# A change to a kernel

A Trainium2 kernel in Tile for eight cores. Each change is traced through the code before it is run; then its result is given, and at the end why.

## The inputs

From the reference program:

~~~python
kernel_name = 'mk_macaron_d1_jaxref_r4_ecf8da'
~~~

The reference program's inputs, by name, type and shape, before any split over the cores:

~~~text
L0_attn_x: bfloat16 [2, 1024, 512]
L0_attn_w_q: bfloat16 [512, 512]
L0_attn_w_k: bfloat16 [512, 512]
L0_attn_w_v: bfloat16 [512, 512]
L0_attn_w_o: bfloat16 [512, 512]
L0_ffn_weight: bfloat16 [512, 512]
L0_ffn_bias: bfloat16 [512]
L0_ffn_ln_gamma: bfloat16 [512]
L0_ffn_ln_beta: bfloat16 [512]
~~~

## The kernel

This version passes the check below. Parts that the changes do not touch are left out, as marked.

~~~python
import numpy as np
import ml_dtypes
import concourse.bass as bass
import concourse.tile as tile
from concourse import mybir
from concourse.libnrt import ArmIdentity
from concourse.kernels.custom_comms.operand import get_peer_info
BF = mybir.dt.bfloat16
F32 = mybir.dt.float32
I16 = mybir.dt.int16
I32 = mybir.dt.int32
AF = mybir.ActivationFunctionType
AL = mybir.AluOpType
AX = mybir.AxisListType
ET = mybir.EngineType
SHIFT = 35.0
L_LO = 1e-25
L_HI = 1e33
SCALE = float(1.0 / np.sqrt(32.0))
def input_shard_spec():
    heads = (("core_b", "hbm"), None)
    return {
        "L0_attn_x": ("core_a", None, None),
        "L0_attn_w_q": heads,
        "L0_attn_w_k": heads,
        "L0_attn_w_v": heads,
    }
def _constants():
    ident = np.eye(128, dtype=np.float32)
# ... lines 30 to 39 left out
    cos = np.tile(np.cos(emb).T, (4, 1))
    sin = np.tile(np.sin(emb).T, (4, 1))
# ... lines 42 to 46 left out
_BY = {}
for _k in range(128):
    _a = ArmIdentity(_k, n=128)
    _BY[_a.logical] = _a
def _peer(arm, r):
    dst = _BY[arm.logical - arm.logical % 8 + r].pa
    return get_peer_info(arm.pa, dst)
def kernel(tc, ins, outs):
# ... lines 55 to 67 left out
    ):
        gat = [cp.tile([128, 4, 4, 128], BF, name=f"gat{t}") for t in range(2)]
        PW = [128, 64, 64]
        crecv = [cp.tile([128, 4, PW[p]], BF, name=f"crecv{p}") for p in range(3)]
        yrecv = [cp.tile([PW[p], 8, 512], BF, name=f"yrecv{p}") for p in range(3)]
        frecv = cp.tile([1, 8, 16], F32, name="frecv")
        crecv_x = cp.tile([128, 4, 256], BF, name="crecv_x")
        yrecv_x = cp.tile([128, 8, 2, 512], BF, name="yrecv_x")
# ... lines 76 to 80 left out
        ) as cc:
            g_sem, c_sem, y_sem = cc.sems[0:2], cc.sems[2:5], (cc.sems[5:7], cc.sems[7:9], cc.sems[9:11])
            f_sem, cx_sem, yx_sem = cc.sems[11], cc.sems[12], cc.sems[13:15]
            def group_send(jobs, with_flag=False):
                total, ftotal = set(), set()
                for arm in tc.SwitchCoreId([ET.Pool], n=128):
                    me = arm.logical % 8
                    g = me // 4 * 4
                    for dst_of, src_of, sem, _ in jobs:
                        inc = 0
                        for d in (1, 2, 3, 0):
                            r = g + (me % 4 + d) % 4
                            info = _peer(arm, r)
                            cc.remote_dma(
                                dst_of(me % 4), src_of(r % 4), remote_sem=sem,
                                pid=info.peer_pid, routing_id=info.peer_routing_id,
                                dma_engine_mask=info.peer_dma_mask,
                            )
                            inc += bin(info.peer_dma_mask).count("1")
                        total.add(inc)
                    if with_flag:
                        finc = 0
                        for r in range(8):
                            info = _peer(arm, r)
                            cc.remote_dma(
                                frecv[:, me, :], flag[:], remote_sem=f_sem, pid=info.peer_pid,
                                routing_id=info.peer_routing_id, dma_engine_mask=info.peer_dma_mask,
                            )
                            finc += bin(_peer(_BY[arm.logical - me + r], me).peer_dma_mask).count("1")
                        ftotal.add(finc)
                assert len(total) == 1, total
                inc = total.pop()
                for k, (_, _, sem, bufs) in enumerate(jobs):
                    cc.wait_inc(sem, inc, acquire=bufs, expected_ns=2200)
                if with_flag:
                    assert len(ftotal) == 1, ftotal
                    cc.wait_inc(f_sem, ftotal.pop(), acquire=[frecv[:]], expected_ns=2200)
            region = tc.manual_schedule(engines={ET.PE, ET.Activation, ET.DVE})
            region.__enter__()
            wf = wp.tile([128, 4, 512], BF, name="wf")
            wv_ = ins["L0_ffn_weight"].rearrange("(o p) f -> p o f", p=128)
            cst = cp.tile([128, 256], BF, name="cst")
            nc.scalar.dma_start(out=wf[:, 0:2, :], in_=wv_[:, 0:2, :])
            nc.scalar.dma_start(out=cst[:], in_=cst_d[:, :])
            nc.scalar.dma_start(out=wf[:, 2:4, :], in_=wv_[:, 2:4, :])
            nc.scalar.preload_act_table_set("natural_log_exp_and_others")
            xs = cp.tile([128, 2, 512], BF, name="xs")
            j = pid % 4
            nc.sync.dma_start(out=xs[:, 0, :], in_=x_d[bass.ds(j * 128, 128), :])
            nc.sync.dma_start(out=xs[0:64, 1, :], in_=x_d[bass.ds(j * 64 + 512, 64), :])
            nc.sync.dma_start(out=xs[64:128, 1, :], in_=x_d[bass.ds(j * 64 + 768, 64), :])
            gb = cp.tile([8, 128], BF, name="gb")
            nc.sync.dma_start(out=gb[0:4, :], in_=ins["L0_ffn_ln_gamma"].rearrange("(a p) -> a p", p=128))
            nc.sync.dma_start(out=gb[4:8, :], in_=ins["L0_ffn_ln_beta"].rearrange("(a p) -> a p", p=128))
            brow0 = cp.tile([1, 512], BF, name="brow0")
            nc.sync.dma_start(out=brow0[:], in_=ins["L0_ffn_bias"].rearrange("(a p) -> a p", a=1))
            wqkv = wp.tile([128, 3, 512], BF, name="wqkv")
            for i, n in enumerate(("L0_attn_w_k", "L0_attn_w_q", "L0_attn_w_v")):
                nc.sync.dma_start(out=wqkv[:, i, :], in_=ins[n][:, :])
            trig = cp.tile([128, 2, 1024], F32, name="trig")
            tv = trig_d[:, :].rearrange("p (a t) -> p a t", a=2)
            for c in range(2):
                nc.sync.dma_start(out=trig[:, :, 512 * c : 512 * c + 512], in_=tv[:, :, 512 * c : 512 * c + 512])
            wo = wp.tile([128, 4, 512], BF, name="wo")
            nc.sync.dma_start(out=wo[:], in_=ins["L0_attn_w_o"].rearrange("(o p) f -> p o f", p=128))
            ident = cst[:, 0:128]
            rot = cst[:, 128:256]
            ones_f = cp.tile([128, 128], F32, name="ones_f")
            nc.vector.memset(ones_f[:], 1.0)
            ones_b = cp.tile([128, 128], BF, name="ones_b")
            nc.vector.memset(ones_b[:], 1.0)
            warm = cp.tile([128, 512], BF, name="warm_rhs")
            nc.vector.memset(warm[:], 0.0)
            eps2 = cp.tile([128, 1], F32, name="eps2")
            nc.vector.memset(eps2[:], 1e-10)
            eps1 = cp.tile([128, 1], F32, name="eps1")
            nc.vector.memset(eps1[:], 1e-5)
            nshift = cp.tile([128, 1], F32, name="nshift")
            nc.vector.memset(nshift[:], -SHIFT)
            mrow = cp.tile([128, 2, 128], BF, name="mrow")
            nc.gpsimd.memset(mrow[:], 0.0)
            nc.gpsimd.memset(mrow[:, 0, 64:128], 1.0)
            nc.gpsimd.memset(mrow[:, 1, 0:64], -1.0e30)
            vaug = cp.tile([128, 8, 4, 33], BF, name="vaug")
            nc.gpsimd.memset(vaug[:, :, :, 32:33], 1.0)
            def ln_stats(src, scale, eps):
                n = src.shape[0]
                st = sp.tile([n, 6], F32, name="st", tag=f"st{n}")
                mv = sp.tile([n, 2], F32, name="mv", tag=f"mv{n}")
                nc.vector.bn_stats(st[:], src)
                nc.vector.bn_aggr(mv[:], st[:])
                return rstd(mv, scale, eps)
            def rstd(mv, scale, eps):
                n = mv.shape[0]
                lnv = sp.tile([n, 1], F32, name="lnv", tag=f"lnv{n}")
                rs = sp.tile([n, 1], F32, name="rs", tag=f"rs{n}")
                nc.scalar.activation(lnv[:], mv[:, 1:2], AF.Ln, bias=eps[0:n], scale=scale)
                nc.scalar.activation(rs[:], lnv[:], AF.Exp, scale=-0.5)
                return mv, rs
            def dummy(n, tag="big"):
                d_ps = pp.tile([128, 512], F32, name="warm", tag=tag)
                for _ in range(n):
                    nc.tensor.matmul(d_ps[:], ones_b[:], warm[:], start=True, stop=True)
            def normed(src, mv, rs, tag):
                n = src.shape[0]
                xn = wk.tile([n, 512], BF, name="xn", tag=f"{tag}{n}", bufs=2)
                nc.vector.tensor_scalar(
                    out=xn[:], in0=src, scalar1=mv[:, 0:1], scalar2=rs[:], op0=AL.subtract, op1=AL.mult
                )
                return xn
            def transposed(xn, tag="m"):
                n = xn.shape[0]
                ps = pp.tile([128, 4, n], BF, name="t_ps", tag=tag)
                for ft in range(4):
                    nc.tensor.transpose(ps[:, ft, :], xn[:, ft * 128 : ft * 128 + 128], ident[0:n, 0:n])
                return ps
            asum = cp.tile([128, 3], F32, name="asum")
            junk = [wk.tile([128, 1024], BF, name=f"junk{i}", tag=f"junk{i}", bufs=1) for i in range(2)]
            wt_ps = []
            def w_transposes(os_):
                for o in os_:
                    for ft in range(4):
                        nc.tensor.transpose(
                            wt_ps[ft // 2][:, ft % 2, o * 128 : o * 128 + 128],
                            wf[:, o, ft * 128 : ft * 128 + 128], ident,
                        )
            def xt_evac(xt_ps):
                xt = wk.tile([128, 4, 128], BF, name="xt", tag="xt", bufs=2)
                for ft in range(4):
                    nc.scalar.activation(
                        xt[:, ft, :], xt_ps[:, ft, :], AF.Identity, scale=gcol[:, ft : ft + 1],
                        bias=gcol[:, 4 + ft : 5 + ft],
                    )
                return xt
            def ffn1(t, xt):
                for ft in range(4):
                    nc.tensor.matmul(ys[t][:], xt[:, ft, :], wt[:, ft, :], start=False, stop=(ft == 3))
            wti = wp.tile([128, 4, 512], I16, name="wti")
            wt = wp.tile([128, 4, 512], BF, name="wt")
            wtg = wp.tile([128, 4, 512], BF, name="wtg")
            wT = wp.tile([128, 3, 4, 128], BF, name="wT")
            wR = wp.tile([128, 2, 4, 128], BF, name="wR")
            x1 = cp.tile([128, 2, 512], BF, name="x1")
            xn2t = [cp.tile([128, 4, 128], BF, name=f"xn2t{t}") for t in range(2)]
            g_job = [
                (lambda s, t=t: gat[t][:, s], lambda r, t=t: xn2t[t][:], g_sem[t], [gat[t][:]]) for t in range(2)
            ]
            def rotated(i):
                src = wT[:, i].rearrange("p f (h a k) -> p (f h) a k", a=2, k=16)
                dst = wR[:, i].rearrange("p f (h a k) -> p (f h) a k", a=2, k=16)
                nc.vector.tensor_scalar(
                    out=dst[:, :, 0, :], in0=src[:, :, 1, :], scalar1=-1.0, scalar2=None, op0=AL.mult
                )
                nc.vector.tensor_copy(dst[:, :, 1, :], src[:, :, 0, :])
            dummy(6)
            wt_ps += [pp.tile([128, 2, 512], BF, name="wt_ps", tag="big") for _ in range(2)]
            nc.scalar.activation(
                junk[0][:], wf[:, 0:2, :].rearrange("p a f -> p (a f)"), AF.Abs, accum_out=asum[:, 0:1]
            )
            w_transposes((0, 1))
            nc.scalar.activation(junk[1][:, 0:512], wf[:, 2, :], AF.Abs, accum_out=asum[:, 1:2])
            nc.vector.tensor_reduce(
                out=asum[:, 2:3], in_=wf[:, 3, :], axis=AX.X, op=AL.add, apply_absolute_value=True
            )
            mv0, rs0 = ln_stats(xs[:, 0, :], 1.0 + 1e-5, eps2)
            w_transposes((2, 3))
            tot = pp.tile([128, 4], F32, name="tot", tag="m")
            nc.tensor.matmul(tot[:, 0:3], ones_f[:], asum[:], start=True, stop=True)
            winv = cp.tile([128, 3], F32, name="winv")
            nc.vector.tensor_reduce(out=winv[:, 2:3], in_=tot[:, 0:3], axis=AX.X, op=AL.add)
            nc.vector.tensor_scalar(
                out=winv[:, 0:1], in0=winv[:, 2:3], scalar1=float(1.0 / (512 * 512)), scalar2=1e-5,
                op0=AL.mult, op1=AL.add,
            )
            nc.vector.reciprocal(winv[:, 1:2], winv[:, 0:1])
            gb_ps = pp.tile([128, 8], BF, name="gb_ps", tag="m")
            nc.tensor.transpose(gb_ps[:], gb[:], cst[0:8, 0:8])
            ys = [pp.tile([128, 512], F32, name="y", tag="o") for _ in range(2)]
            nc.tensor.matmul(ys[0][:], ident, xs[:, 0, :], start=True, stop=False)
            dummy(2, "m")
            for ft in range(2, 4):
                nc.scalar.activation(wti[:, ft, :], wt_ps[1][:, ft % 2, :], AF.Copy, scale=winv[:, 1:2])
            xn = normed(xs[:, 0, :], mv0, rs0, "xn")
            gcol = cp.tile([128, 8], F32, name="gcol")
            nc.vector.tensor_scalar(out=gcol[:], in0=gb_ps[:], scalar1=0.5, scalar2=None, op0=AL.mult)
            for ft in range(2):
                nc.vector.tensor_scalar(
                    out=wti[:, ft, :], in0=wt_ps[0][:, ft, :], scalar1=winv[:, 1:2], scalar2=None, op0=AL.mult,
                )
            xt_ps = transposed(xn)
            dummy(4, "m")
            for ft in range(4):
                nc.vector.tensor_scalar(
                    out=wt[:, ft, :], in0=wti[:, ft, :], scalar1=-1.0, scalar2=1.0, op0=AL.max, op1=AL.min
                )
            brow = cp.tile([1, 512], BF, name="brow")
            nc.vector.tensor_scalar(out=brow[:], in0=brow0[:], scalar1=0.5, scalar2=None, op0=AL.mult)
            xt = xt_evac(xt_ps)
            w_ps = [transposed(wqkv[:, i, :], "big") for i in range(2)]
            nc.tensor.matmul(ys[1][:], ident, xs[:, 1, :], start=True, stop=False)
            dummy(1, "m")
            ffn1_0 = [
                nc.tensor.matmul(ys[0][:], xt[:, ft, :], wt[:, ft, :], start=False, stop=False) for ft in range(4)
            ]
            nc.tensor.matmul(ys[0][:], ones_b[0:1, :], brow[:], start=False, stop=True)
            nc.tensor.matmul(ys[1][:], ones_b[0:1, :], brow[:], start=False, stop=False)
            mv1, rs1 = ln_stats(xs[:, 1, :], 1.0 + 1e-5, eps2)
            nc.scalar.copy(wT[:, 0], w_ps[0][:])
            mv2, rs2 = ln_stats(ys[0][:], 1.0, eps1)
            xn = normed(xs[:, 1, :], mv1, rs1, "xn")
            dummy(4, "m")
            xt_ps = transposed(xn)
            xt = xt_evac(xt_ps)
            w_psv = transposed(wqkv[:, 2, :], "m")
            rotated(0)
            xn2 = normed(ys[0][:], mv2, rs2, "xn2")
            dummy(2, "big")
            xt2_ps = transposed(xn2)
            nc.vector.tensor_copy(xn2t[0][:], xt2_ps[:])
            group_send(g_job[0:1])
            nc.scalar.copy(wT[:, 1], w_ps[1][:])
            ffn1(1, xt)
            nc.scalar.copy(wT[:, 2], w_psv[:])
            rotated(1)
            for ft in range(4):
                nc.vector.tensor_scalar(
                    out=wtg[:, ft, :], in0=wt[:, ft, :], scalar1=gcol[:, ft : ft + 1], scalar2=None, op0=AL.mult
                )
            nc.scalar.copy(x1[:, 0, :], ys[0][:])
            mv3, rs3 = ln_stats(ys[1][:], 1.0, eps1)
            woT = wp.tile([128, 4, 512], BF, name="woT")
            brow2 = cp.tile([1, 2, 512], BF, name="brow2")
            for half in range(2):
                w_ps = pp.tile([128, 2, 512], BF, name="wo_ps", tag="big")
                for o in range(4):
                    for f in range(2):
                        ft = 2 * half + f
                        nc.tensor.transpose(
                            w_ps[:, f, o * 128 : o * 128 + 128], wo[:, o, ft * 128 : ft * 128 + 128], ident
                        )
                nc.scalar.copy(woT[:, 2 * half : 2 * half + 2, :], w_ps[:])
            bcol = cp.tile([128, 4], BF, name="bcol")
            nc.vector.tensor_copy(bcol[:], gcol[:, 4:8])
            b_ps = pp.tile([1, 512], F32, name="b_ps", tag="m")
            nc.tensor.matmul(b_ps[:], ones_b[0:1, 0:1], brow[:], start=True, stop=False)
            for ft in range(4):
                nc.tensor.matmul(b_ps[:], bcol[:, ft : ft + 1], wt[:, ft, :], start=False, stop=(ft == 3))
            xn2 = normed(ys[1][:], mv3, rs3, "xn2")
            xt2_ps = transposed(xn2)
            nc.vector.tensor_copy(xn2t[1][:], xt2_ps[:])
            group_send(g_job[1:2])
            nc.scalar.copy(x1[:, 1, :], ys[1][:])
            nc.vector.tensor_copy(brow2[:, 0, :], b_ps[:])
            nc.vector.tensor_tensor(out=brow2[:, 1, :], in0=b_ps[:], in1=brow2[:, 0, :], op=AL.subtract)
            qk = [cp.tile([128, 1024], BF, name="kT"), cp.tile([128, 1024], BF, name="qT")]
            kT, qT = qk
            pend = {}
            def proj(which, g):
                ps = pp.tile([128, 2, 256], F32, name="pj", tag="m" if g else "big")
                for a, w in enumerate((wT,) if g else (wT, wR)):
                    for ft in range(4):
                        if g < 2:
                            tok = gat[0][:, 2 * g : 2 * g + 2, ft, :]
                        else:
                            tok = gat[1][:, :, ft, 64 * (g - 2) : 64 * (g - 2) + 64]
                        nc.tensor.matmul(ps[:, a, :], w[:, which, ft, :], tok, start=(ft == 0), stop=(ft == 3))
                if g:
                    sb = wk.tile([128, 256], BF, name="pj_sb", tag="pj_sb")
                    if g == 1:
                        nc.scalar.copy(sb[:], ps[:, 0, :])
                    else:
                        nc.vector.tensor_copy(sb[:], ps[:, 0, :])
                    pend[which, g] = (ps, sb)
                else:
                    pend[which, g] = (ps, None)
            def rope(which, g):
                ps, sb = pend.pop((which, g))
                cs = slice(256 * g, 256 * g + 256)
                if sb is not None:
                    nc.tensor.matmul(ps[:, 1, :], rot, sb[:], start=True, stop=True)
                tmp = wk.tile([128, 2, 256], F32, name="tmp", tag="tmp")
                nc.vector.tensor_tensor(out=tmp[:], in0=ps[:, 0:2, :], in1=trig[:, :, cs], op=AL.mult)
                eng = nc.gpsimd if which == 0 else nc.vector
                eng.tensor_tensor(out=qk[which][:, cs], in0=tmp[:, 0, :], in1=tmp[:, 1, :], op=AL.add)
            def vproj(g):
                ps = pp.tile([128, 2, 128], F32, name="vps", tag="m")
                for k in range(2):
                    for ft in range(4):
                        if g < 2:
                            nc.tensor.matmul(
                                ps[:, k, :], gat[0][:, 2 * g + k, ft, :], wT[:, 2, ft, :],
                                start=(ft == 0), stop=(ft == 3),
                            )
                            continue
                        for b in range(2):
                            nc.tensor.matmul(
                                ps[64 * b : 64 * b + 64, k, :],
                                gat[1][:, 2 * k + b, ft, 64 * (g - 2) : 64 * (g - 2) + 64],
                                wT[:, 2, ft, :], start=(ft == 0), stop=(ft == 3),
                            )
                out = vaug[:, 2 * g : 2 * g + 2, :, 0:32]
                src = ps[:].rearrange("p k (h d) -> p k h d", h=4)
                if g < 2:
                    nc.scalar.copy(out, src)
                else:
                    nc.vector.tensor_copy(out, src)
            PIECES = [[(0, 1), (2, 3)], [(4, 5)], [(6, 7)]]
            ctxT = [cp.tile([128, 256 * len(g)], BF, name=f"ctxT{p}") for p, g in enumerate(PIECES)]
            CHUNKS = {
# ... lines 390 to 392 left out
            UNITS = [(grp, kts, pair) for grp in CHUNKS for kts in CHUNKS[grp] for pair in range(2)]
            o_tiles = {}
            probs = {}
            def scores(i):
                grp, kts, pair = UNITS[i]
                s_ps = pp.tile([128, 2, 512], F32, name="s_ps", tag="big")
                segs = []
                col = 0
                for kt in kts:
                    qs = [q for q in grp if q >= kt]
                    n = 128 * len(qs)
                    for hh in range(2):
                        h = 2 * pair + hh
                        hp = slice(32 * h, 32 * h + 32)
                        kc = kT[hp, kt * 128 : kt * 128 + 128]
                        c0, q0 = col, qs[0] * 128
                        if kt in grp:
                            nc.tensor.matmul(
                                s_ps[:, hh, col : col + 128], mrow[hp.start : hp.start + 1, 0, :],
                                mrow[hp.start : hp.start + 1, 1, :], start=True, stop=False,
                            )
                            nc.tensor.matmul(
                                s_ps[:, hh, col : col + 128], kc, qT[hp, q0 : q0 + 128], start=False, stop=True
                            )
                            c0, q0 = c0 + 128, q0 + 128
                        if c0 < col + n:
                            nc.tensor.matmul(
                                s_ps[:, hh, c0 : col + n], kc, qT[hp, q0 : (qs[-1] + 1) * 128], start=True, stop=True
                            )
                    for q in qs:
                        segs.append((kt, q, col))
                        col += 128
                pt = pb.tile([128, 2, 512], BF, name="pt", tag="pt")
                nc.scalar.activation(pt[:, :, 0:col], s_ps[:, :, 0:col], AF.Exp, bias=nshift[:], scale=SCALE)
                probs[i] = (pt, segs)
            def weigh(i):
                grp, kts, pair = UNITS[i]
                if grp not in o_tiles:
                    o_tiles[grp] = [pp.tile([128, 2, 4, 33], F32, name="o_ps", tag="o"), 0]
                o_ps = o_tiles[grp][0]
                total = 4 * sum(q + 1 for q in grp)
                pt, segs = probs.pop(i)
                for kt, q, c0 in segs:
                    for hh in range(2):
                        h = 2 * pair + hh
                        k = o_tiles[grp][1]
                        nc.tensor.matmul(
                            o_ps[:, grp.index(q), h, :], pt[:, hh, c0 : c0 + 128], vaug[:, kt, h, :],
                            start=(k == 0), stop=(k == total - 1),
                        )
                        o_tiles[grp][1] += 1
            def to_ctx(cq, dst, split=1):
                n = cq.shape[1]
                c_ps = pp.tile([128, n, 128], BF, name="c_ps", tag="m")
                for i in range(n):
                    nc.tensor.transpose(c_ps[:, i, :], cq[:, i, :], ident)
                if split == 2:
                    nc.vector.tensor_copy(dst, c_ps[:, 0, :].rearrange("p (a t) -> p a t", a=2))
                else:
                    nc.vector.tensor_copy(dst.rearrange("p (n t) -> p n t", n=n), c_ps[:])
            sums = cp.tile([1, 4], F32, name="sums")
            flag = cp.tile([1, 16], F32, name="flag")
            def normalise(k):
                grp = (2 * k, 2 * k + 1)
                o_ps = o_tiles[grp][0]
                ls = o_ps[:, :, :, 32:33]
                lc = sp.tile([128, 2, 4, 1], F32, name="lc", tag="lc")
                nc.vector.tensor_scalar(out=lc[:], in0=ls, scalar1=L_HI, scalar2=L_LO, op0=AL.min, op1=AL.max)
                rl = sp.tile([128, 2, 4, 1], F32, name="rl", tag="rl")
                nc.vector.reciprocal(rl[:], lc[:])
                cq = wk.tile([128, 2, 4, 32], BF, name="cq", tag="cq")
                nc.vector.tensor_tensor(
                    out=cq[:], in0=o_ps[:, :, :, 0:32], in1=rl[:].to_broadcast([128, 2, 4, 32]), op=AL.mult
                )
                p = max(k - 1, 0)
                to_ctx(
                    cq[:].rearrange("p a h d -> p a (h d)"),
                    ctxT[p][:, 256 * (k % 2) : 256 * (k % 2) + 256] if p == 0 else ctxT[p][:],
                )
                eq = sp.tile([128, 2, 4, 1], BF, name="eq", tag="eq")
                nc.vector.tensor_tensor(out=eq[:], in0=lc[:], in1=ls, op=AL.is_equal)
                cnt = pp.tile([1, 8], F32, name="cnt", tag="m")
                nc.tensor.matmul(
                    cnt[:], ones_b[:, 0:1], eq[:].rearrange("p a b c -> p (a b c)"), start=True, stop=True
                )
                nc.vector.tensor_reduce(out=sums[:, k : k + 1], in_=cnt[:], axis=AX.X, op=AL.add)
            def exact():
                ctx_x = cp.tile([128, 4, 256], BF, name="ctx_x")
                for q in range(8):
                    cqs = wk.tile([128, 1, 128], BF, name="cqs", tag="cqs", bufs=2)
                    nk = 128 * (q + 1)
                    qc = slice(128 * q, 128 * q + 128)
                    for h in range(4):
                        hp = slice(32 * h, 32 * h + 32)
                        s2 = pp.tile([128, 1024], F32, name="s2", tag="big")
                        for k0 in range(0, nk, 512):
                            k1 = min(k0 + 512, nk)
                            nc.tensor.matmul(s2[:, k0:k1], qT[hp, qc], kT[hp, k0:k1], start=True, stop=True)
                        mx = sp.tile([128, 3], F32, name="mx", tag="mx", bufs=2)
                        nc.vector.memset(mx[:, 1:2], -3.0e38)
                        nc.vector.tensor_reduce(out=mx[:, 0:1], in_=s2[:, 0 : nk - 64], axis=AX.X, op=AL.max)
                        nc.vector.tensor_reduce(
                            out=mx[64:128, 1:2], in_=s2[64:128, nk - 64 : nk], axis=AX.X, op=AL.max
                        )
                        nc.vector.tensor_tensor(out=mx[:, 2:3], in0=mx[:, 0:1], in1=mx[:, 1:2], op=AL.max)
                        dg = wk.tile([128, 128], BF, name="dg", tag="dg", bufs=2)
# ... lines 499 to 501 left out
                        st = pp.tile([128, 1024], F32, name="sT", tag="big")
# ... lines 503 to 508 left out
                        pt = pb.tile([128, 1024], BF, name="ptx", tag="pt")
                        nc.scalar.activation(pt[:, 0:nk], st[:, 0:nk], AF.Exp, scale=SCALE)
                        o2 = pp.tile([128, 33], F32, name="o2", tag="m")
                        for kt in range(q + 1):
# ... lines 513 to 516 left out
                        r2 = sp.tile([128, 1], F32, name="r2", tag="r2", bufs=2)
                        nc.vector.reciprocal(r2[:], o2[:, 32:33])
                        nc.vector.tensor_scalar(
                            out=cqs[:, 0, hp], in0=o2[:, 0:32], scalar1=r2[:], scalar2=None, op0=AL.mult
                        )
                    if q < 4:
                        to_ctx(cqs[:], ctx_x[:, q, 0:128])
                    else:
                        r, col = 2 * (q % 2), 128 + 64 * (q // 2 - 2)
                        to_ctx(cqs[:], ctx_x[:, r : r + 2, col : col + 64], split=2)
                return ctx_x
            def piece_job(p):
                w = PW[p]
                return (lambda s: crecv[p][:, s, :], lambda r: ctxT[p][:, r * w : r * w + w], c_sem[p], [crecv[p][:]])
            def tail_project(cr, sel, t, tag="m"):
                n = cr.shape[2]
                o = pp.tile([n, 512], F32, name="op", tag=tag)
                nc.tensor.matmul(o[:], sel, x1[:, t, :], start=True, stop=False)
                for s in range(4):
                    nc.tensor.matmul(o[:], cr[:, s, :], woT[:, s, :], start=False, stop=(s == 3))
                x2 = wk.tile([n, 512], BF, name="x2", tag=f"x2{n}", bufs=2)
                mv, rs = ln_stats(o[:], 1.0 + 1e-5, eps2)
                nc.vector.tensor_copy(x2[:], o[:])
                return x2, normed(x2[:], mv, rs, "xn")
            def tail_ffn(state, warmth=0):
                x2, xn = state
                n = x2.shape[0]
                y = pp.tile([n, 512], F32, name="y2", tag="o")
                nc.tensor.matmul(y[:], ident[0:n, 0:n], x2[:], start=True, stop=False)
                for k in range(2):
                    nc.tensor.matmul(y[:], ones_b[0:1, 0:n], brow2[:, k, :], start=False, stop=False)
                dummy(warmth)
                xt_ps = transposed(xn)
                xt = wk.tile([128, 4, n], BF, name="xt", tag=f"xt{n}", bufs=2)
                nc.vector.tensor_copy(xt[:], xt_ps[:])
                for ft in range(4):
                    nc.tensor.matmul(y[:], xt[:, ft, :], wtg[:, ft, :], start=False, stop=(ft == 3))
                yo = wk.tile([n, 512], BF, name="yo", tag=f"yo{n}", bufs=2)
                nc.vector.tensor_copy(yo[:], y[:])
                return yo
            def project_of(p, tag="m"):
                return tail_project(
                    crecv[p], ident if p == 0 else cst[:, 64 * (p - 1) : 64 * p], min(p, 1), tag
                )
            def final(p, yo):
                w = PW[p]
                t0 = (0, 512, 768)[p]
                for arm in tc.SwitchCoreId([ET.Pool, ET.SP], n=128):
                    me = arm.logical % 8
                    info = _peer(arm, 0)
                    cc.remote_dma(
                        yrecv[p][:, me, :], yo[:], remote_sem=y_sem[p][me // 4], pid=info.peer_pid,
                        routing_id=info.peer_routing_id, dma_engine_mask=info.peer_dma_mask,
                    )
                    if me == 0:
                        for b in range(2):
                            inc = sum(
                                bin(_peer(_BY[arm.logical + 4 * b + r], 0).peer_dma_mask).count("1")
                                for r in range(4)
                            )
                            got = yrecv[p][:, 4 * b : 4 * b + 4, :]
                            cc.wait_inc(y_sem[p][b], inc, acquire=[got])
                            nc.sync.dma_start(
                                out=out_d[b, t0 : t0 + 4 * w, :].rearrange("(j p) f -> p j f", p=w), in_=got
                            )
            held = {}
            fill = {
                0: lambda: proj(0, 2),
                1: lambda: (rope(0, 2), proj(1, 2)),
                2: lambda: (rope(1, 2), vproj(2)),
                3: lambda: normalise(0),
                4: lambda: proj(0, 3),
                5: lambda: (rope(0, 3), proj(1, 3)),
                6: lambda: (rope(1, 3), normalise(1), group_send([piece_job(0)])),
                7: lambda: vproj(3),
                12: lambda: (normalise(2), group_send([piece_job(1)])),
                13: lambda: held.update(a=project_of(0)),
                16: lambda: (held.update(ya=tail_ffn(held["a"])), final(0, held["ya"])),
                17: lambda: held.update(b=project_of(1)),
            }
            proj(0, 0)
            proj(1, 0)
            rope(0, 0)
            rope(1, 0)
            vproj(0)
            proj(0, 1)
            proj(1, 1)
            scores(0)
            scores(1)
            rope(0, 1)
            rope(1, 1)
            vproj(1)
            for i in range(len(UNITS)):
                if i + 2 < len(UNITS):
                    scores(i + 2)
                weigh(i)
                fill.get(i, lambda: None)()
            normalise(3)
            bad = sp.tile([1, 1], F32, name="bad")
            nc.vector.tensor_reduce(out=bad[:], in_=sums[:, 0:4], axis=AX.X, op=AL.add)
            nc.vector.tensor_scalar(
                out=flag[:], in0=bad[:].to_broadcast([1, 16]), scalar1=4095.5, scalar2=None, op0=AL.is_lt
            )
            group_send([piece_job(2)], with_flag=True)
            yB = tail_ffn(held["b"])
            final(1, yB)
            dummy(6)
            yC = tail_ffn(project_of(2), 6)
            anybad = sp.tile([1, 1], F32, name="anybad")
            nc.vector.tensor_reduce(
                out=anybad[:], in_=frecv[:].rearrange("p a b -> p (a b)"), axis=AX.X, op=AL.add
            )
            flag_i = sp.tile([1, 1], I32, name="flag_i")
            nc.vector.tensor_copy(flag_i[:], anybad[:])
            final(2, yC)
            v = nc.values_load(flag_i[:])
            with tc.If(v > 0):
                ctx_x = exact()
                group_send([(lambda s: crecv_x[:, s, :], lambda r: ctx_x[:, r, :], cx_sem, [crecv_x[:]])])
                y_x = cp.tile([128, 2, 512], BF, name="y_x")
                for t in range(2):
                    yt = tail_ffn(tail_project(crecv_x[:, :, 128 * t : 128 * t + 128], ident, t))
                    nc.vector.tensor_copy(y_x[:, t, :], yt[:])
                for arm in tc.SwitchCoreId([ET.Pool, ET.SP], n=128):
                    me = arm.logical % 8
# ... lines 642 to 661 left out
~~~

## The check

Each version is built for the chip and then run in the instruction-level simulator with its race detector on. The run must end, and the outputs must be finite and agree with the reference within bounds. A version can fail by a data race, a semaphore race, a deadlock, NaN or inf, wrong values, a read of memory that it has not written, or a refusal by the build. The simulator fills memory that was never written with NaN and refuses most reads of bytes that still belong to an earlier tile. Tile gives a tile its slot at its first write; tiles of one tag take their slots in the order in which the code first writes them, while other ready work may be reordered; a deadlock over slots is found when the kernel is built.

## Change 1, to the kernel above

~~~diff
--- before.py
+++ after.py
@@ -121,8 +121,8 @@
             wv_ = ins["L0_ffn_weight"].rearrange("(o p) f -> p o f", p=128)
             cst = cp.tile([128, 256], BF, name="cst")
             nc.scalar.dma_start(out=wf[:, 0:2, :], in_=wv_[:, 0:2, :])
+            nc.scalar.dma_start(out=wf[:, 2:4, :], in_=wv_[:, 2:4, :])
             nc.scalar.dma_start(out=cst[:], in_=cst_d[:, :])
-            nc.scalar.dma_start(out=wf[:, 2:4, :], in_=wv_[:, 2:4, :])
             nc.scalar.preload_act_table_set("natural_log_exp_and_others")
             xs = cp.tile([128, 2, 512], BF, name="xs")
             j = pid % 4
@@ -177,10 +177,11 @@
                 nc.scalar.activation(lnv[:], mv[:, 1:2], AF.Ln, bias=eps[0:n], scale=scale)
                 nc.scalar.activation(rs[:], lnv[:], AF.Exp, scale=-0.5)
                 return mv, rs
-            def dummy(n, tag="big"):
-                d_ps = pp.tile([128, 512], F32, name="warm", tag=tag)
+            def dummy(n, where=None):
+                if where is None:
+                    where = pp.tile([128, 512], F32, name="warm", tag="big")[:]
                 for _ in range(n):
-                    nc.tensor.matmul(d_ps[:], ones_b[:], warm[:], start=True, stop=True)
+                    nc.tensor.matmul(where, ones_b[:], warm[:], start=True, stop=True)
             def normed(src, mv, rs, tag):
                 n = src.shape[0]
                 xn = wk.tile([n, 512], BF, name="xn", tag=f"{tag}{n}", bufs=2)
@@ -232,20 +233,22 @@
                     out=dst[:, :, 0, :], in0=src[:, :, 1, :], scalar1=-1.0, scalar2=None, op0=AL.mult
                 )
                 nc.vector.tensor_copy(dst[:, :, 1, :], src[:, :, 0, :])
-            dummy(6)
+            ys = [pp.tile([128, 512], F32, name="y", tag="o") for _ in range(2)]
+            spare = ys[1][:]
+            dummy(7, spare)
             wt_ps += [pp.tile([128, 2, 512], BF, name="wt_ps", tag="big") for _ in range(2)]
             nc.scalar.activation(
                 junk[0][:], wf[:, 0:2, :].rearrange("p a f -> p (a f)"), AF.Abs, accum_out=asum[:, 0:1]
             )
-            w_transposes((0, 1))
             nc.scalar.activation(junk[1][:, 0:512], wf[:, 2, :], AF.Abs, accum_out=asum[:, 1:2])
             nc.vector.tensor_reduce(
                 out=asum[:, 2:3], in_=wf[:, 3, :], axis=AX.X, op=AL.add, apply_absolute_value=True
             )
+            w_transposes((0, 1))
             mv0, rs0 = ln_stats(xs[:, 0, :], 1.0 + 1e-5, eps2)
-            w_transposes((2, 3))
             tot = pp.tile([128, 4], F32, name="tot", tag="m")
             nc.tensor.matmul(tot[:, 0:3], ones_f[:], asum[:], start=True, stop=True)
+            w_transposes((2, 3))
             winv = cp.tile([128, 3], F32, name="winv")
             nc.vector.tensor_reduce(out=winv[:, 2:3], in_=tot[:, 0:3], axis=AX.X, op=AL.add)
             nc.vector.tensor_scalar(
@@ -255,20 +258,19 @@
             nc.vector.reciprocal(winv[:, 1:2], winv[:, 0:1])
             gb_ps = pp.tile([128, 8], BF, name="gb_ps", tag="m")
             nc.tensor.transpose(gb_ps[:], gb[:], cst[0:8, 0:8])
-            ys = [pp.tile([128, 512], F32, name="y", tag="o") for _ in range(2)]
             nc.tensor.matmul(ys[0][:], ident, xs[:, 0, :], start=True, stop=False)
-            dummy(2, "m")
             for ft in range(2, 4):
                 nc.scalar.activation(wti[:, ft, :], wt_ps[1][:, ft % 2, :], AF.Copy, scale=winv[:, 1:2])
             xn = normed(xs[:, 0, :], mv0, rs0, "xn")
-            gcol = cp.tile([128, 8], F32, name="gcol")
-            nc.vector.tensor_scalar(out=gcol[:], in0=gb_ps[:], scalar1=0.5, scalar2=None, op0=AL.mult)
             for ft in range(2):
                 nc.vector.tensor_scalar(
                     out=wti[:, ft, :], in0=wt_ps[0][:, ft, :], scalar1=winv[:, 1:2], scalar2=None, op0=AL.mult,
                 )
+            gcol = cp.tile([128, 8], F32, name="gcol")
+            nc.vector.tensor_scalar(out=gcol[:], in0=gb_ps[:], scalar1=0.5, scalar2=None, op0=AL.mult)
+            dummy(1, spare)
             xt_ps = transposed(xn)
-            dummy(4, "m")
+            dummy(5, spare)
             for ft in range(4):
                 nc.vector.tensor_scalar(
                     out=wt[:, ft, :], in0=wti[:, ft, :], scalar1=-1.0, scalar2=1.0, op0=AL.max, op1=AL.min
@@ -277,39 +279,35 @@
             nc.vector.tensor_scalar(out=brow[:], in0=brow0[:], scalar1=0.5, scalar2=None, op0=AL.mult)
             xt = xt_evac(xt_ps)
             w_ps = [transposed(wqkv[:, i, :], "big") for i in range(2)]
-            nc.tensor.matmul(ys[1][:], ident, xs[:, 1, :], start=True, stop=False)
-            dummy(1, "m")
-            ffn1_0 = [
-                nc.tensor.matmul(ys[0][:], xt[:, ft, :], wt[:, ft, :], start=False, stop=False) for ft in range(4)
-            ]
+            dummy(1, spare)
+            for ft in range(4):
+                nc.tensor.matmul(ys[0][:], xt[:, ft, :], wt[:, ft, :], start=False, stop=False)
             nc.tensor.matmul(ys[0][:], ones_b[0:1, :], brow[:], start=False, stop=True)
-            nc.tensor.matmul(ys[1][:], ones_b[0:1, :], brow[:], start=False, stop=False)
             mv1, rs1 = ln_stats(xs[:, 1, :], 1.0 + 1e-5, eps2)
             nc.scalar.copy(wT[:, 0], w_ps[0][:])
             mv2, rs2 = ln_stats(ys[0][:], 1.0, eps1)
             xn = normed(xs[:, 1, :], mv1, rs1, "xn")
-            dummy(4, "m")
+            dummy(5, spare)
             xt_ps = transposed(xn)
             xt = xt_evac(xt_ps)
-            w_psv = transposed(wqkv[:, 2, :], "m")
             rotated(0)
             xn2 = normed(ys[0][:], mv2, rs2, "xn2")
-            dummy(2, "big")
+            dummy(4, spare)
             xt2_ps = transposed(xn2)
             nc.vector.tensor_copy(xn2t[0][:], xt2_ps[:])
             group_send(g_job[0:1])
             nc.scalar.copy(wT[:, 1], w_ps[1][:])
+            nc.tensor.matmul(ys[1][:], ident, xs[:, 1, :], start=True, stop=False)
+            nc.tensor.matmul(ys[1][:], ones_b[0:1, :], brow[:], start=False, stop=False)
             ffn1(1, xt)
+            w_psv = transposed(wqkv[:, 2, :], "m")
             nc.scalar.copy(wT[:, 2], w_psv[:])
             rotated(1)
-            for ft in range(4):
-                nc.vector.tensor_scalar(
-                    out=wtg[:, ft, :], in0=wt[:, ft, :], scalar1=gcol[:, ft : ft + 1], scalar2=None, op0=AL.mult
-                )
             nc.scalar.copy(x1[:, 0, :], ys[0][:])
             mv3, rs3 = ln_stats(ys[1][:], 1.0, eps1)
             woT = wp.tile([128, 4, 512], BF, name="woT")
-            brow2 = cp.tile([1, 2, 512], BF, name="brow2")
+            brow2 = cp.tile([33, 512], BF, name="brow2")
+            nc.gpsimd.memset(brow2[:], 0.0)
             for half in range(2):
                 w_ps = pp.tile([128, 2, 512], BF, name="wo_ps", tag="big")
                 for o in range(4):
@@ -325,13 +323,18 @@
             nc.tensor.matmul(b_ps[:], ones_b[0:1, 0:1], brow[:], start=True, stop=False)
             for ft in range(4):
                 nc.tensor.matmul(b_ps[:], bcol[:, ft : ft + 1], wt[:, ft, :], start=False, stop=(ft == 3))
+            nc.vector.tensor_copy(brow2[0:1, :], b_ps[:])
             xn2 = normed(ys[1][:], mv3, rs3, "xn2")
-            xt2_ps = transposed(xn2)
-            nc.vector.tensor_copy(xn2t[1][:], xt2_ps[:])
-            group_send(g_job[1:2])
-            nc.scalar.copy(x1[:, 1, :], ys[1][:])
-            nc.vector.tensor_copy(brow2[:, 0, :], b_ps[:])
-            nc.vector.tensor_tensor(out=brow2[:, 1, :], in0=b_ps[:], in1=brow2[:, 0, :], op=AL.subtract)
+            nc.vector.tensor_tensor(out=brow2[32:33, :], in0=b_ps[:], in1=brow2[0:1, :], op=AL.subtract)
+            def send_tile1():
+                xt2_ps = transposed(xn2)
+                nc.vector.tensor_copy(xn2t[1][:], xt2_ps[:])
+                nc.scalar.copy(x1[:, 1, :], ys[1][:])
+                group_send(g_job[1:2])
+                for ft in range(4):
+                    nc.vector.tensor_scalar(
+                        out=wtg[:, ft, :], in0=wt[:, ft, :], scalar1=gcol[:, ft : ft + 1], scalar2=None, op0=AL.mult
+                    )
             qk = [cp.tile([128, 1024], BF, name="kT"), cp.tile([128, 1024], BF, name="qT")]
             kT, qT = qk
             pend = {}
@@ -380,10 +383,7 @@
                             )
                 out = vaug[:, 2 * g : 2 * g + 2, :, 0:32]
                 src = ps[:].rearrange("p k (h d) -> p k h d", h=4)
-                if g < 2:
-                    nc.scalar.copy(out, src)
-                else:
-                    nc.vector.tensor_copy(out, src)
+                nc.vector.tensor_copy(out, src)
             PIECES = [[(0, 1), (2, 3)], [(4, 5)], [(6, 7)]]
             ctxT = [cp.tile([128, 256 * len(g)], BF, name=f"ctxT{p}") for p, g in enumerate(PIECES)]
             CHUNKS = {
@@ -464,13 +464,16 @@
                 nc.vector.tensor_tensor(
                     out=cq[:], in0=o_ps[:, :, :, 0:32], in1=rl[:].to_broadcast([128, 2, 4, 32]), op=AL.mult
                 )
+                eq = sp.tile([128, 2, 4, 1], BF, name="eq", tag="eq")
+                nc.vector.tensor_tensor(out=eq[:], in0=lc[:], in1=ls, op=AL.is_equal)
+                pend["n", k] = (cq, eq)
+            def context(k):
+                cq, eq = pend.pop(("n", k))
                 p = max(k - 1, 0)
                 to_ctx(
                     cq[:].rearrange("p a h d -> p a (h d)"),
                     ctxT[p][:, 256 * (k % 2) : 256 * (k % 2) + 256] if p == 0 else ctxT[p][:],
                 )
-                eq = sp.tile([128, 2, 4, 1], BF, name="eq", tag="eq")
-                nc.vector.tensor_tensor(out=eq[:], in0=lc[:], in1=ls, op=AL.is_equal)
                 cnt = pp.tile([1, 8], F32, name="cnt", tag="m")
                 nc.tensor.matmul(
                     cnt[:], ones_b[:, 0:1], eq[:].rearrange("p a b c -> p (a b c)"), start=True, stop=True
@@ -528,36 +531,41 @@
             def piece_job(p):
                 w = PW[p]
                 return (lambda s: crecv[p][:, s, :], lambda r: ctxT[p][:, r * w : r * w + w], c_sem[p], [crecv[p][:]])
-            def tail_project(cr, sel, t, tag="m"):
+            def project(cr, sel, t, part, o=None):
                 n = cr.shape[2]
-                o = pp.tile([n, 512], F32, name="op", tag=tag)
-                nc.tensor.matmul(o[:], sel, x1[:, t, :], start=True, stop=False)
-                for s in range(4):
+                if part == 0:
+                    o = pp.tile([n, 512], F32, name="op", tag="m")
+                    nc.tensor.matmul(o[:], sel, x1[:, t, :], start=True, stop=False)
+                for s in ((0, 1), (2, 3))[part]:
                     nc.tensor.matmul(o[:], cr[:, s, :], woT[:, s, :], start=False, stop=(s == 3))
+                return o
+            def tail_norm(o):
+                n = o.shape[0]
                 x2 = wk.tile([n, 512], BF, name="x2", tag=f"x2{n}", bufs=2)
                 mv, rs = ln_stats(o[:], 1.0 + 1e-5, eps2)
                 nc.vector.tensor_copy(x2[:], o[:])
                 return x2, normed(x2[:], mv, rs, "xn")
-            def tail_ffn(state, warmth=0):
+            def tail_in(state):
                 x2, xn = state
                 n = x2.shape[0]
                 y = pp.tile([n, 512], F32, name="y2", tag="o")
-                nc.tensor.matmul(y[:], ident[0:n, 0:n], x2[:], start=True, stop=False)
-                for k in range(2):
-                    nc.tensor.matmul(y[:], ones_b[0:1, 0:n], brow2[:, k, :], start=False, stop=False)
-                dummy(warmth)
+                nc.tensor.matmul(y[:], ones_b[0:33, 0:n], brow2[:], start=True, stop=False)
                 xt_ps = transposed(xn)
                 xt = wk.tile([128, 4, n], BF, name="xt", tag=f"xt{n}", bufs=2)
                 nc.vector.tensor_copy(xt[:], xt_ps[:])
-                for ft in range(4):
+                return x2, y, xt
+            def tail_mm(state, fts):
+                x2, y, xt = state
+                for ft in fts:
                     nc.tensor.matmul(y[:], xt[:, ft, :], wtg[:, ft, :], start=False, stop=(ft == 3))
+            def tail_out(state):
+                x2, y, xt = state
+                n = x2.shape[0]
                 yo = wk.tile([n, 512], BF, name="yo", tag=f"yo{n}", bufs=2)
-                nc.vector.tensor_copy(yo[:], y[:])
+                nc.vector.tensor_tensor(out=yo[:], in0=y[:], in1=x2[:], op=AL.add)
                 return yo
-            def project_of(p, tag="m"):
-                return tail_project(
-                    crecv[p], ident if p == 0 else cst[:, 64 * (p - 1) : 64 * p], min(p, 1), tag
-                )
+            def project_of(p, part, o=None):
+                return project(crecv[p], ident if p == 0 else cst[:, 64 * (p - 1) : 64 * p], min(p, 1), part, o)
             def final(p, yo):
                 w = PW[p]
                 t0 = (0, 512, 768)[p]
@@ -579,31 +587,35 @@
                             nc.sync.dma_start(
                                 out=out_d[b, t0 : t0 + 4 * w, :].rearrange("(j p) f -> p j f", p=w), in_=got
                             )
-            held = {}
+            H = {}
             fill = {
                 0: lambda: proj(0, 2),
-                1: lambda: (rope(0, 2), proj(1, 2)),
-                2: lambda: (rope(1, 2), vproj(2)),
-                3: lambda: normalise(0),
-                4: lambda: proj(0, 3),
+                1: lambda: (proj(1, 2), rope(0, 2)),
+                2: lambda: (normalise(0), rope(1, 2), vproj(2)),
+                3: lambda: dummy(1),
+                4: lambda: (context(0), proj(0, 3)),
                 5: lambda: (rope(0, 3), proj(1, 3)),
-                6: lambda: (rope(1, 3), normalise(1), group_send([piece_job(0)])),
-                7: lambda: vproj(3),
-                12: lambda: (normalise(2), group_send([piece_job(1)])),
-                13: lambda: held.update(a=project_of(0)),
-                16: lambda: (held.update(ya=tail_ffn(held["a"])), final(0, held["ya"])),
-                17: lambda: held.update(b=project_of(1)),
+                6: lambda: (normalise(1), rope(1, 3)),
+                7: lambda: (context(1), group_send([piece_job(0)]), vproj(3)),
+                11: lambda: H.update(a=project_of(0, 0)),
+                12: lambda: (normalise(2), project_of(0, 1, H["a"]), H.update(a=tail_norm(H["a"]))),
+                13: lambda: (context(2), group_send([piece_job(1)])),
+                14: lambda: H.update(a=tail_in(H["a"])),
+                15: lambda: tail_mm(H["a"], (0, 1)),
+                16: lambda: (tail_mm(H["a"], (2, 3)), H.update(ya=tail_out(H["a"])), final(0, H["ya"])),
+                17: lambda: (H.update(b=project_of(1, 0)), project_of(1, 1, H["b"]), H.update(b=tail_norm(H["b"]))),
             }
             proj(0, 0)
             proj(1, 0)
             rope(0, 0)
             rope(1, 0)
-            vproj(0)
+            send_tile1()
             proj(0, 1)
-            proj(1, 1)
             scores(0)
             scores(1)
+            proj(1, 1)
             rope(0, 1)
+            vproj(0)
             rope(1, 1)
             vproj(1)
             for i in range(len(UNITS)):
@@ -612,16 +624,24 @@
                 weigh(i)
                 fill.get(i, lambda: None)()
             normalise(3)
+            H["b"] = tail_in(H["b"])
+            context(3)
             bad = sp.tile([1, 1], F32, name="bad")
             nc.vector.tensor_reduce(out=bad[:], in_=sums[:, 0:4], axis=AX.X, op=AL.add)
             nc.vector.tensor_scalar(
                 out=flag[:], in0=bad[:].to_broadcast([1, 16]), scalar1=4095.5, scalar2=None, op0=AL.is_lt
             )
             group_send([piece_job(2)], with_flag=True)
-            yB = tail_ffn(held["b"])
-            final(1, yB)
+            tail_mm(H["b"], range(4))
+            final(1, tail_out(H["b"]))
             dummy(6)
-            yC = tail_ffn(project_of(2), 6)
+            o = project_of(2, 0)
+            project_of(2, 1, o)
+            state = tail_norm(o)
+            dummy(7)
+            state = tail_in(state)
+            tail_mm(state, range(4))
+            yC = tail_out(state)
             anybad = sp.tile([1, 1], F32, name="anybad")
             nc.vector.tensor_reduce(
                 out=anybad[:], in_=frecv[:].rearrange("p a b -> p (a b)"), axis=AX.X, op=AL.add
@@ -635,7 +655,12 @@
                 group_send([(lambda s: crecv_x[:, s, :], lambda r: ctx_x[:, r, :], cx_sem, [crecv_x[:]])])
                 y_x = cp.tile([128, 2, 512], BF, name="y_x")
                 for t in range(2):
-                    yt = tail_ffn(tail_project(crecv_x[:, :, 128 * t : 128 * t + 128], ident, t))
+                    cr = crecv_x[:, :, 128 * t : 128 * t + 128]
+                    o = project(cr, ident, t, 0)
+                    project(cr, ident, t, 1, o)
+                    st = tail_in(tail_norm(o))
+                    tail_mm(st, range(4))
+                    yt = tail_out(st)
                     nc.vector.tensor_copy(y_x[:, t, :], yt[:])
                 for arm in tc.SwitchCoreId([ET.Pool, ET.SP], n=128):
                     me = arm.logical % 8
~~~

### Trace

1. Hunks, in order.
 - The ACT-queue DMA of `wf[:, 2:4]` moves ahead of `cst`.
 - `dummy` takes a target AP, or else allocates a "big" tile.
 - `ys` (tag "o") is allocated first, and `spare = ys[1][:]` receives the early dummies. `tot` moves between the two `w_transposes` calls.
 - `gcol` moves after the `wti` writes.
 - The `ys[1]` start matmul and its bias move down to just before `ffn1(1, xt)`. `w_psv` moves after it.
 - `brow2` becomes [33,512], is cleared on Pool, and has rows 0 and 32 filled.
 - `send_tile1` collects the tile-1 transpose, the `x1[:,1]` copy, the send and `wtg`.
 - `vproj` always evacuates on DVE.
 - `normalise` splits into `normalise` and `context`.
 - The tail splits into `project`, `tail_norm`, `tail_in`, `tail_mm` and `tail_out`. The residual moves from PE to a DVE add.
 - `fill` and the surrounding order change. The exact branch uses the new helpers.

2. DMA order. `ident` is `cst[:, 0:128]`. Its first PE reader is `w_transposes((0, 1))`, which depends on the `cst` DMA through Tile. Only timing changes.

3. Spare bank. Do the dummies damage a live sum? `dummy(7, spare)` writes all of `ys[1]`, a [128,512] F32 tile, exactly one bank. `ys[0]` opens with `start=True, stop=False` and stays open across `dummy(1)`, `dummy(5)` and `dummy(1)`. The Trainium skill's PSUM page says that `first_mm` clears bits only in the bank of its own output, and `ys[0]` is another bank. The last spare write is `dummy(4, spare)`. Then `nc.tensor.matmul(ys[1][:], ident, xs[:, 1, :], start=True, stop=False)` overwrites, the bias adds, and `ffn1(1, xt)` closes with `stop=(ft == 3)`. Nobody reads `ys[1]` before `mv3`. No dummy follows its start. Closed.

4. Early slots. `ys[1]` is now written before `ys[0]`; both were already live together, so "o" holds two. Tag "m" runs `tot`, `gb_ps`, `xt_ps`, second `xt_ps`, `xt2_ps`, `w_psv`, `b_ps`. Suppose two slots: `xt_ps` needs `tot` released by the `winv` reduce, and the second `xt_ps` needs `gb_ps` released by `gcol`. Both DVE readers depend only on earlier PE work. In "big", the two `wt_ps` go first, then two `w_ps`, which wait for the four `wti` writes; those need `winv`, hence `tot`, already issued on PE. No cycle.

5. `tot` order. PE is in order: `w_transposes((0, 1))`, `tot`, `w_transposes((2, 3))`. `tot` needs all three `asum` columns, from ACT and DVE, which read only `wf`. The `wti` writes come after both transposes. Closed.

6. `brow2`. Are 33 rows legal and written? `nc.gpsimd.memset(brow2[:], 0.0)` is SBUF on Pool and covers all 33 partitions. Row 0 receives bf16(`b_ps`). The subtract reads PSUM partition 0 and SBUF `brow2[0:1]`, and writes partition 32, a quadrant start. One input is PSUM and one SBUF, so the Trainium skill's VectorE hang condition, two SBUF tensor inputs in different quadrants, does not apply. The matmul `ones_b[0:33, 0:n]` by `brow2[:]` has K=33 on both sides from partition 0. It gives row 0 + row 32 + 31 zero rows, the same hi+lo sum. Both rows are written in code before the first tail read, and Tile orders the memset before them. Closed.

7. `send_tile1`. `xn2` is bound to tile 1's value when called and is not rebound. The call follows `rope(1, 0)` and precedes fill 0's `proj(0, 2)`, the first `gat[1]` reader. Could cores wait on each other? PE needs `gat[0]` for `proj(0,0)`; every core sends tile 0 earlier. The tile-1 send needs nothing beyond that. Pool's later add in `rope(0, 1)` may queue behind the `gat[1]` wait, but no peer's tile-1 send needs that add. `wtg` and `x1[:, 1]` are written here, and first read at fill 15 and fill 17. Closed.

8. Prologue slots in "m": `proj(0, 1)` A, `proj(1, 1)` B. `rope(0, 1)` reads A, `vproj(0)` takes A, `rope(1, 1)` reads B, `vproj(1)` takes A again. `pj_sb` has two live, as it had already. ACT does two exps before the `proj(1, 1)` copy; they need only scores over columns 0 to 255, roped for g=0. `vaug` tiles 0 and 1 exist before `weigh(0)`, and `scores(2)` follows `rope(1, 1)`. Closed.

9. Is `normalise(0)` at fill 2 too early? `CHUNKS` is left out. An `s_ps` half holds 512 columns, four 128-blocks. Group (2,3) has 2+2+2+1=7 blocks, so at least two chunks, four units. The passing `normalise(1)` ran at fill 6, after units 0 to 6; units come in pairs, so groups 0 and 1 total at most six, and group 0 has exactly units 0 and 1. `weigh(1)` therefore supplies the last of 4·(1+2)=12 matmuls. Fill 2 is late enough. By the same reckoning group 1 ends at unit 5. `normalise(2)` keeps fill 12.

10. "o" slots in the loop. o0 begins at `weigh(0)`, o1 at `weigh(2)`; o0 is released at fill 2. o2 begins about `weigh(6)`; o1 is released at fill 6. o3 begins about `weigh(12)`, taking o1's slot. `normalise(2)` at fill 12 releases o2. The new early `y2` at fill 14 takes that slot and frees it in `tail_out` at fill 16. After `normalise(3)`, `tail_in(H["b"])` has both slots free. No wait points forward.

11. "m" in the loop. `op` opens at fill 11 and is finished and read at fill 12, with no other "m" write between. Fill 4 takes `c_ps`, `cnt` and `proj(0, 3)`, each evacuated in order. `dummy(1)` at fill 3 takes "big" after an exp already issued, with no reader needed. Closed.

12. `context`. Keys `("n", k)` cannot meet `(0 or 1, g)`. `cq` and `eq` are consumed before the next `normalise`: 2/4, 6/7, 12/13, end/end. `context(1)` precedes the send of `ctxT[0]`; `context(2)` precedes that of `ctxT[1]`; `context(3)` precedes `bad`, so all four `sums` columns are written.

13. Receives. `crecv[0]` is sent at fill 7 and read at fill 11; `crecv[1]` at 13 and 17. Each core sends before its own read, and `wait_inc(... acquire=bufs)` guards the bytes. Semaphores and counts are unchanged. `final(0)` still follows the piece 1 send on every core. No cycle.

14. Tail values. Part 0 does x1 and s=0,1; part 1 does s=2,3 with stop. `y` is bias plus the four ft terms (0,1 then 2,3). `tail_out` adds `x2`, the same bf16 value formerly passed through identity. `tensor_tensor` has one PSUM and one SBUF input with bf16 SBUF output, and it is legal. `x2` for b is not overwritten by c: tag `x264` has `bufs=2`. The exact branch calls both parts in order. Lines of `exact` and the end are left out; nothing printed there uses a removed name.

15. Weighing. No fault was found. The riskiest new access is `brow2[32:33]` read through the K=33 matmul, closed by the full memset and the two DVE row writes. Next is the early `normalise(0)`, closed by the block count. The forecast is a pass, with remaining doubt in the unseen pool sizes.

Verdict before the run: it passes the check (chance of passing: 84 in 100).

### Result

The version passed the check.

## Why change 1 passed

A near version deadlocked:

~~~text
concourse.bass_interp.DeadlockException: Deadlock detected!
Tile vps_1493 (needed by I-1494, InstMatmult from kernel.py::373) is waiting for a slot of tag 'm' of pool 'psum' (bufs=2); all of that tag's slots are held by pj_1453, pj_1486.
If the tiles on a line above must be live at the same time, raise bufs= for their tag or give some of them another tag.
Core 0, ins I-1495, InstMatmult from kernel.py::373 deadlocked waiting for instruction I-1494, InstMatmult from kernel.py::373 to start in instruction I-1495
Core 0, ins I-1496, InstMatmult from kernel.py::373 deadlocked waiting for instruction I-1495, InstMatmult from kernel.py::373 to start in instruction I-1496
[cut]
~~~

From that version to this one:

~~~diff
--- before.py
+++ after.py
@@ -615,6 +615,6 @@
             scores(1)
             proj(1, 1)
+            rope(0, 1)
             vproj(0)
-            rope(0, 1)
             rope(1, 1)
             vproj(1)
~~~

The place most easily broken is tag "m" in the prologue. `proj(0, 1)` and `proj(1, 1)` each take an "m" tile, and the message gives that tag `bufs=2`. Each tile stays held until its `rope` call, where PE writes `ps[:, 1, :]` with `rot` and DVE multiplies `ps[:, 0:2, :]` into `tmp`. `vproj(0)` has moved behind both projections and needs a third tile. The line that keeps it right is `rope(0, 1)` standing before `vproj(0)`: the first tile is read out and its slot passes to `vps`. Then the DVE copy in `vproj(0)` frees that slot again for `vproj(1)`.

The near version differs only in having `vproj(0)` before `rope(0, 1)`. Its message shows `vps_1493` waiting while `pj_1453` and `pj_1486` hold all the slots; these are the tiles of `proj(0, 1)` and `proj(1, 1)`, the only `pj` tiles of tag "m" that the code writes before `vproj(0)`, since `proj` takes "big" for g=0. The only releases lie behind the `vproj(0)` matmuls on PE, so the wait cannot end.

The old kernel called `vproj(0)` before `proj(0, 1)`, so no third tile was wanted. The rule, that a new tile of a tag whose slots are all held needs an earlier one released ahead of it, comes from the message and the stated slot order. The deadlock yields no program for a chip.

The trace in hindsight. Step 8 decided it: it gives the slot sequence A, B, `rope(0, 1)`, `vproj(0)`, `rope(1, 1)`, `vproj(1)`, the order the near version breaks.

Step 3 is false in "No dummy follows its start": `dummy(1)` at fill 3, `dummy(6)` and `dummy(7)` follow, but they write "big" tiles, not `ys[1]`.

Step 7 is false in "may queue behind the `gat[1]` wait": `cc.wait_inc` here holds no engine; later users of `gat[1]` wait.

Step 4 guessed "Suppose two slots"; the message confirms 2 for "m". Step 9 worked around the left-out `CHUNKS` by counting 7 blocks for group (2,3) and taking the old fill 6 as a bound, giving two and four units; that recounts correctly. The pass settles the doubt over slots under the checker.

To carry over. When a call that allocates a PSUM tile is moved past other allocations of the same tag, count the tiles still held there against `bufs`, and check that a holder's last use, on whichever engine, waits for no PE work that stands behind the new tile's first write in the fixed PE order.
